# A change to a kernel

A Trainium2 kernel in raw Bass. Each change is traced through the code before it is run; then its result is given, and at the end why.

## The inputs

From the reference program:

~~~python
kernel_name = 'mk_hybrid_d1_jaxref_r8_a47c65'
~~~

The reference program's inputs, by name, type and shape:

~~~text
L0_attn_a_hidden_states: float32 [2, 512, 256]
L0_attn_a_w_qkv: float32 [768, 256]
L0_attn_a_b_qkv: float32 [768]
L0_attn_a_w_out: float32 [256, 256]
L0_attn_a_b_out: float32 [256]
L0_attn_b_q_kernel: float32 [16, 256, 128]
L0_attn_b_kv_kernel: float32 [2, 8, 256, 128]
L0_attn_b_out_kernel: float32 [16, 128, 256]
L0_attn_b_q_norm_scale: float32 [128]
L0_attn_b_k_norm_scale: float32 [128]
L0_ffn_wg_router: float32 [32, 256]
L0_ffn_w_gate: float32 [32, 256, 176]
L0_ffn_w_up: float32 [32, 256, 176]
L0_ffn_w_down: float32 [32, 176, 256]
L0_ffn_ws_gate: float32 [256, 352]
L0_ffn_ws_up: float32 [256, 352]
L0_ffn_ws_down: float32 [352, 256]
~~~

## The kernel

This version passes the check below. Parts that the changes do not touch are left out, as marked.

~~~python
from contextlib import ExitStack
import concourse.bass as bass
import numpy as np
from concourse import mybir
ALU = mybir.AluOpType
ACT = mybir.ActivationFunctionType
F32 = mybir.dt.float32
F32R = mybir.dt.float32r
BF16 = mybir.dt.bfloat16
I32 = mybir.dt.int32
U16 = mybir.dt.uint16
U32 = mybir.dt.uint32
X = mybir.AxisListType.X
P = 128
D = 256
DC = D // P
TOK = 1024
TILES = TOK // P
BATCHES = 2
BT = TILES // BATCHES
SEQ = BT * P
E = 32
TOP_K = 6
F_EXP = 176
F_SH = 352
CAP = 2 * (TOK * TOP_K // E)
SLOTS = E * CAP
ST = 2
MAIN = ST * P
assert CAP == MAIN + P
MOST_FULL = min(E, (TOK * TOP_K) // (MAIN + 1))
CLEARED = 16 * (SLOTS // P // (2 * TOP_K) + -(-E // (2 * TOP_K)))
ROUNDS = (MOST_FULL + 7) // 8
F_HALF = F_EXP // 2
GU = 2 * F_EXP
EW = DC * GU + 2 * D
SHT = (F_SH + P - 1) // P
SW = 3 * D
LOGITS, PICKS, PLACES, FULL = range(1, 5)
NOWHERE = 1.0e6
NQ = 16
NKV = 8
HD = 128
WINDOW = 128
QKV_B = (NQ + 2 * NKV) * HD
WB = QKV_B - 4 * HD
CH = 4
K_CHUNKS = NKV // CH
Q_CHUNKS = NQ // CH
CHUNKS = 2 * K_CHUNKS + Q_CHUNKS
T_ORDER = [2, 3, 0, 1, 4, 5]
PLACE = [0, 1, 2, 3, 2, 3]
T_STEP = [3, 4, 4, 5, 6, 7]
SCALE_B = 0.08838834764831845
EPS_LN = 1e-5
EPS_RMS = 1e-6
MASKED = -1e30
OVER = 21504
STEPS_RSQRT = 12
STEPS_A = 2 * BT + STEPS_RSQRT + 2 * BT
STEPS_B = 2 * BT + STEPS_RSQRT + BT * (2 * STEPS_RSQRT + 1) + 3 * NKV * BT
RSQRT_MAGIC = float(0x5F3759DF)
class Steps:
    def __init__(self, engine, sem, base=0):
        self.engine, self.sem, self.base, self.n = engine, sem, base, 0
    def did(self, instruction):
        self.n += 1
        return instruction.then_inc(self.sem, 1)
    def wait(self):
        self.engine.wait_ge(self.sem, self.base + self.n)
def program(nc, x_in, w_qkv_a, b_qkv_a, w_out_a, b_out_a, w_qkv_b, w_out_b, q_scale, k_scale, w_router,
            w_shared, w_gate_up, w_down, identity_in, before_in, rope_in, mask_in, slot_rows, expert_out, out):
    with ExitStack() as ctx:
        def sb(name, shape, dt=F32):
            return ctx.enter_context(nc.sbuf_tensor(name, shape, dt))
        def sem(name):
            return ctx.enter_context(nc.semaphore(name))
# ... lines 78 to 83 left out
        raw = sb("raw", [P, 2, EW])
# ... lines 85 to 87 left out
        before = sb("before", [P, 2, P], BF16)
# ... lines 89 to 105 left out
        def part(start, *shape):
            n = int(np.prod(shape))
            v = over[:, start:start + n]
            names = " ".join(f"d{k}" for k in range(len(shape)))
            if len(shape) > 1:
                v = v.rearrange(f"p ({names}) -> p {names}",
                                **{f"d{k}": s for k, s in enumerate(shape[:-1])})
            return v, start + n
# ... lines 114 to 160 left out
        bank = [ctx.enter_context(nc.psum_tensor(f"bank{k}", [P, 512], F32)) for k in range(8)]
# ... lines 162 to 171 left out
        def phase(prefix, names):
            return {n: sem(f"{prefix}_{n}") for n in names.split()}
# ... lines 174 to 182 left out
        def split(t, n):
            return t.rearrange("p (c n) -> p c n", c=n)
        def rsqrt_step(k, steps, value, eps, scale, n):
# ... lines 186 to 201 left out
            steps.did(op)
        def normalise(steps, first, ready, count=BT):
            tiles = [x_tok[:, bass.ds(first + i, 1), :].rearrange("p o d -> p (o d)") for i in range(count)]
            for i in range(count):
# ... lines 206 to 213 left out
            for i in range(count):
                nc.vector.tensor_scalar(xn[:, i, :], tiles[i], mean_var[:, i, 0:1], rstd[:, 0, i:i + 1],
                                        ALU.subtract, ALU.mult).then_inc(ready, 1)
        def transpose_batch(done):
            for c in range(DC):
                for i in range(BT):
                    last = nc.tensor.transpose(bank[c][:, i * P:(i + 1) * P], xn[:, i, c * P:(c + 1) * P],
                                               identity[:, :])
                last.then_inc(done, 1)
        def matmul3(out, hi, lo, rhs_hi, rhs_lo, start, stop):
            nc.tensor.matmul(out, hi, rhs_lo, start=start, stop=False)
            nc.tensor.matmul(out, lo, rhs_hi, start=False, stop=False)
            return nc.tensor.matmul(out, hi, rhs_hi, start=False, stop=stop)
        wa_hi = halves[:, 0, 0:DC * 3 * D].rearrange("p (c n) -> p c n", c=DC)
        wa_lo = halves[:, 1, 0:DC * 3 * D].rearrange("p (c n) -> p c n", c=DC)
        def wb(k, c, chunk):
            n = CH * HD
            if chunk == CHUNKS - 1:
                return (xT_hi, xT_lo)[k][:, c, SEQ:SEQ + n]
            return halves[:, k, c * WB + chunk * n:c * WB + (chunk + 1) * n]
        def places(n, start, *shape):
            size = int(np.prod(shape))
            return [halves[:, k, start:start + n * size].rearrange("p (k n) -> p k n", k=n) for k in range(2)], \
                start + n * size
        (wf_hi, wf_lo), at = places(2, 0, SW)
        (h_hi, h_lo), at = places(2, at, SEQ)
        (we_hi, we_lo), at = places(2, at, EW)
# ... lines 241 to 243 left out
        def shared_loads(sp, s):
            for j in range(SHT):
                if j >= 2:
                    sp.wait_ge(s["whi"], j - 1)
                    sp.wait_ge(s["wlo"], j - 1)
                sp.dma_start(raw[:, j % 2, 0:SW], w_shared[j]).then_inc((s["raw0"], s["raw1"])[j % 2], 16)
        def expert_traffic(sp, s):
            ins, outs = (s["in0"], s["in1"]), (s["out0"], s["out1"])
            rows_of, out_of = (t.rearrange("(e r) d -> e r d", r=CAP) for t in (slot_rows, expert_out))
            row_view, out_view = (t[:, 0:MAIN, :].rearrange("e (p m) d -> e p (m d)", m=ST)
                                  for t in (rows_of, out_of))
            def gate_up(e, par, early=False):
                if early:
                    sp.wait_ge(s["wlo"], e + 2)
                else:
                    sp.wait_ge(s["ewlo"], e - 1)
                sp.dma_start(raw[:, 1 - par, 0:DC * GU],
                             w_gate_up[bass.ds(e, 1)].rearrange("o p n -> p (o n)")) \
                    .then_inc((s["raw1"], s["raw0"])[par], 16)
            def down(e, par, early=False):
                if not early:
                    sp.wait_ge(s["edlo"], e - 1)
                sp.dma_start(raw[0:F_HALF, 1 - par, DC * GU:EW],
                             w_down[bass.ds(e, 1)].rearrange("o p n -> p (o n)")) \
                    .then_inc((s["dn0"], s["dn1"])[par], 16)
            def rows(e, par, early=False):
                if not early:
                    sp.wait_ge(s["t_mm"], e - 1)
                sp.dma_start(rows_in[:, par].rearrange("p m d -> p (m d)"),
                             row_view[bass.ds(e, 1)].rearrange("o p n -> p (o n)")).then_inc(ins[par], 16)
            def results(e, par):
                sp.wait_ge(s["copied"], ST * e + ST)
                sp.dma_start(out_view[bass.ds(e, 1)].rearrange("o p n -> p (o n)"),
                             rows_out[:, par].rearrange("p m d -> p (m d)")).then_inc(outs[par], 16)
            for e in range(2):
                gate_up(e, e, early=True)
                down(e, e, early=True)
            sp.wait_ge(s["sent"], 16 * TILES * TOP_K)
            for e in range(2):
                rows(e, e, early=True)
            for e in range(2):
                rows(e + 2, e)
                gate_up(e + 2, e)
                if e:
                    results(e - 1, 1 - e)
                down(e + 2, e)
            with sp.Fori(1, E // 2 - 1) as k:
                for par in range(2):
                    e = 2 * k + par
                    rows(e + 2, par)
                    gate_up(e + 2, par)
                    results(e - 1, 1 - par)
                    down(e + 2, par)
            results(E - 3, (E - 3) % 2)
            sp.wait_ge(s["routed"], FULL)
            count = sp.value_load(full_count[0:1, 0:1], min_val=1, max_val=MOST_FULL)
            def load_more(j, first=False):
                for done in (s["edlo"], s["t_mm"]):
                    sp.wait_ge(done, E - 1 if first else j + E)
                e = sp.value_load(full_ids[0:1, bass.ds(j, 1)], min_val=0, max_val=E - 1)
                sp.dma_start(raw[:, 1, 0:DC * GU],
                             w_gate_up[bass.ds(e, 1)].rearrange("o p n -> p (o n)")).then_inc(s["raw1"], 16)
                sp.dma_start(raw[0:F_HALF, 1, DC * GU:EW],
                             w_down[bass.ds(e, 1)].rearrange("o p n -> p (o n)")).then_inc(s["dn0"], 16)
                sp.dma_start(rows_in[:, 0, 0, :], rows_of[bass.ds(e, 1), MAIN:CAP, :]
                             .rearrange("o p d -> p (o d)")).then_inc(s["in0"], 16)
                return e
            load_more(0, first=True)
            for e in range(E - 2, E):
                results(e, e % 2)
            with sp.Fori(0, count) as j:
                e = sp.value_load(full_ids[0:1, bass.ds(j, 1)], min_val=0, max_val=E - 1)
                load_more(j + 1)
                sp.wait_ge(s["copied"], j + (ST * E + 1))
                sp.dma_start(out_of[bass.ds(e, 1), MAIN:CAP, :].rearrange("o p d -> p (o d)"),
                             rows_out[:, 0, 0, :]).then_inc(s["out0"], 16)
        @block.sync
        def _(sp):
            xv = x_in.rearrange("(b i p) d -> b p i d", b=BATCHES, p=P)
            for b in range(BATCHES):
                sp.dma_start(x_tok[:, b * BT:(b + 1) * BT, :], xv[b]).then_inc(x_loaded, 16)
            sp.dma_start(identity[:, :], identity_in).then_inc(const_loaded, 16)
            sp.dma_start(w_raw_a[:, :, :], w_qkv_a.rearrange("(c p) n -> p c n", p=P)).then_inc(wa_loaded, 16)
            sp.dma_start(b_qkv_sb[:, :], b_qkv_a).then_inc(wa_loaded, 16)
            sp.dma_start(w_out_a_sb[:, :, :], w_out_a.rearrange("(c p) n -> p c n", p=P)) \
# ... lines 329 to 389 left out
                def scores(q):
                    if q >= 2:
                        pe.wait_ge(a["exp"], BT * b + q - 1)
                    for c in range(DC):
                        last = nc.tensor.matmul(bank[q % 2][:, :], qkT[:, c, q * P:(q + 1) * P],
                                                qkT[:, DC + c, :], start=c == 0, stop=c == DC - 1)
                    last.then_inc(a["s_mm"], 1)
                def probs_transposed(q):
                    pe.wait_ge(a["p"], BT * b + q + 1)
                    if q >= 2:
                        pe.wait_ge(a["pt"], BT * b + q - 1)
                    for k in range(BT):
                        last = nc.tensor.transpose(bank[2 + q % 2][:, k * P:(k + 1) * P],
                                                   p_a[:, q % 2, k * P:(k + 1) * P], identity[:, :])
                    last.then_inc(a["pt_mm"], 1)
# ... lines 405 to 424 left out
        def ffn_pe(pe, s):
# ... lines 426 to 462 left out
            def down(j, h):
                u = 2 * j + h
                pe.wait_ge(s["hhi"], u + 1)
                pe.wait_ge(s["hlo"], u + 1)
                for m in range(DC):
                    w = slice(2 * D + m * P, 2 * D + (m + 1) * P)
                    last = matmul3(bank[2 * h + m][:, :], wf_hi[:, j % 2, w], wf_lo[:, j % 2, w],
                                   h_hi[:, h, :], h_lo[:, h, :], j == 0, j == SHT - 1)
                last.then_inc(s["d_mm"], 1)
# ... lines 472 to 485 left out
            for i in range(TILES):
# ... lines 487 to 493 left out
                if i % 2:
                    last.then_inc(s["yt_mm"], 1)
            def turn_rows(k, par, first=False):
                e = 2 * k + par
                pe.wait_ge((s["in0"], s["in1"])[par], 16 * k + 16)
                if first:
                    pe.wait_ge(s["x"], TILES // 2)
                else:
                    pe.wait_ge(s["tlo"], DC * e)
                for c in range(DC):
                    for m in range(ST):
                        last = nc.tensor.transpose(bank[c][:, m * P:(m + 1) * P],
                                                   rows_in[:, par, m, c * P:(c + 1) * P], identity[:, :])
                last.then_inc(s["t_mm"], 1)
            def gate_up(k, par, m, early):
                e = 2 * k + par
                u = ST * e + m
                v = ST * par + m
                if m == 0:
                    pe.wait_ge(s["whi"], e + SHT + 1)
                    pe.wait_ge(s["ewlo"], e + 1)
                    pe.wait_ge(s["tlo"], DC * e + DC)
                if not (early and v < 2):
# ... lines 517 to 522 left out
                last.then_inc(s["gu_mm"], 1)
            def turn_hidden(u, v, early=False):
                pe.wait_ge(s["h"], u + 1)
                if not (early and v < 2):
                    pe.wait_ge(s["htlo"], u - 1)
                for k in range(2):
                    last = nc.tensor.transpose(bank[4 + v % 2][0:F_HALF, k * P:(k + 1) * P],
                                               h_sb[:, v % 2, k * F_HALF:(k + 1) * F_HALF], identity[:, :])
                last.then_inc(s["ht_mm"], 1)
            def down_rows(e, par, m, u, v, early=False):
                if m == 0:
                    pe.wait_ge(s["dhi"], e + 1)
                    pe.wait_ge(s["edlo"], e + 1)
                pe.wait_ge(s["htlo"], u + 1)
                if not (early and v < 2):
                    pe.wait_ge(s["copied"], u - 1)
                for k in range(2):
                    h = slice(k * P, (k + 1) * P)
                    w = slice(DC * GU + k * D, DC * GU + (k + 1) * D)
                    last = matmul3(bank[6 + v % 2][:, 0:D], he_hi[0:F_HALF, v % 2, h], he_lo[0:F_HALF, v % 2, h],
                                   we_hi[0:F_HALF, par, w], we_lo[0:F_HALF, par, w], k == 0, k == 1)
                last.then_inc(s["dn_mm"], 1)
            def pair(k, early=False, end=False):
                for v in range(2 * ST):
                    par, m = v // ST, v % ST
                    u = 2 * ST * k + v
                    gate_up(k, par, m, early)
                    if m == 0 and not (end and par):
                        turn_rows(k + par, 1 - par)
                    if not (early and v < 1):
                        turn_hidden(u - 1, (v - 1) % (2 * ST), early)
                    if not (early and v < 2):
                        w = (v - 2) % (2 * ST)
                        down_rows((u - 2 - w % ST) // ST if early else 2 * k + (v - 2) // ST, w // ST, w % ST,
                                  u - 2, w, early)
# ... lines 558 to 567 left out
            with pe.Fori(0, count) as j:
                pe.wait_ge(s["in0"], 16 * j + 16 * (E // 2 + 1))
                pe.wait_ge(s["tlo"], DC * j + DC * E)
                for c in range(DC):
                    last = nc.tensor.transpose(bank[c][:, 0:P], rows_in[:, 0, 0, c * P:(c + 1) * P],
                                               identity[:, :])
                last.then_inc(s["t_mm"], 1)
                pe.wait_ge(s["whi"], j + (E + SHT + 1))
                pe.wait_ge(s["ewlo"], j + (E + 1))
                pe.wait_ge(s["tlo"], DC * j + DC * (E + 1))
                pe.wait_ge(s["h"], j + ST * E)
# ... lines 579 to 588 left out
                last.then_inc(s["ht_mm"], 1)
                pe.wait_ge(s["edlo"], j + (E + 1))
                pe.wait_ge(s["htlo"], j + (ST * E + 1))
                pe.wait_ge(s["copied"], j + ST * E)
                for k in range(2):
                    h, w = slice(k * P, (k + 1) * P), slice(DC * GU + k * D, DC * GU + (k + 1) * D)
                    last = matmul3(bank[6][:, 0:D], he_hi[0:F_HALF, 0, h], he_lo[0:F_HALF, 0, h],
                                   we_hi[0:F_HALF, 0, w], we_lo[0:F_HALF, 0, w], k == 0, k == 1)
                last.then_inc(s["dn_mm"], 1)
        def attention_b_pe(pe):
            pe.wait_ge(bb["whi"], 2 * DC)
            pe.wait_ge(bb["wlo"], 2 * DC)
            pe.wait_ge(wb_loaded, 32)
            with pe.Fori(0, BATCHES) as b:
# ... lines 603 to 606 left out
                def project(i, c):
                    n = CHUNKS * i + c
                    if n >= 2:
                        prev = CHUNKS * ((n - 2) // CHUNKS), (n - 2) % CHUNKS
                        if prev[1] < K_CHUNKS + Q_CHUNKS:
                            done = (K_CHUNKS + Q_CHUNKS) * (prev[0] // CHUNKS) + prev[1] + 1
                            pe.wait_ge(bb["sq"], (K_CHUNKS + Q_CHUNKS) * BT * b + done)
                            pe.wait_ge(bb["rotated"], (K_CHUNKS + Q_CHUNKS) * BT * b + done)
                        else:
                            pe.wait_ge(bb["v"], K_CHUNKS * BT * b + K_CHUNKS * (prev[0] // CHUNKS)
# ... lines 617 to 622 left out
                def transposed(i, m):
# ... lines 624 to 631 left out
                    for k in range(CH):
                        last = nc.tensor.transpose(bank[2][:, k * P:(k + 1) * P], roped[PLACE[c]][:, k, :],
                                                   identity[:, :])
                    last.then_inc(bb["t_mm"], 1)
                def scores(i, g):
                    n = NKV * i + g
# ... lines 638 to 648 left out
                def probs_transposed(i, g):
                    n = NKV * i + g
                    base = NKV * BT * b
                    pe.wait_ge(bb["p"], base + n + 1)
                    if n >= 1:
                        pe.wait_ge(bb["pt"], base + n)
                    for k in range(2) if i else (1,):
                        for h in range(2):
                            last = nc.tensor.transpose(bank[3][:, (2 * k + h) * P:(2 * k + h + 1) * P],
                                                       p_b[:, n % 2, h, k * P:(k + 1) * P], identity[:, :])
                    last.then_inc(bb["pt_mm"], 1)
# ... lines 660 to 672 left out
                def project_out(i, g):
                    pe.wait_ge(bb["e"], NKV * (BT * b + i) + g + 1)
                    if g == 0 and i:
                        pe.wait_ge(bb["x"], BT * b + i)
                    for h in range(2 * g, 2 * g + 2):
                        last = nc.tensor.matmul(bank[4][:, 0:D], encT[:, h, :], w_out_b_sb[:, h, :],
                                                start=h == 0, stop=h == NQ - 1)
                    last.then_inc(bb["o_mm"], 1)
# ... lines 681 to 706 left out
        def _(pe):
            attention_a_pe(pe)
            ffn_pe(pe, f[0])
            attention_b_pe(pe)
            ffn_pe(pe, f[1])
# ... lines 712 to 722 left out
                def exponentials(q):
                    act.wait_ge(a["max"], BT * b + q + 1)
                    if q >= 2:
                        act.wait_ge(a["pt_mm"], BT * b + q - 1)
                    nc.scalar.activation(p_a[:, q % 2, :], bank[q % 2][:, :], ACT.Exp, bias=nb[:, q, 0:1],
                                         scale=1.0 / 16.0, accum_out=lsum[:, q, 0:1]).then_inc(a["exp"], 1)
                def copy_probs(q):
                    act.wait_ge(a["pt_mm"], BT * b + q + 1)
                    nc.scalar.activation(pT_a[:, :, q * P:(q + 1) * P], split(bank[2 + q % 2][:, :], BT),
                                         ACT.Copy).then_inc(a["pt"], 1)
# ... lines 733 to 741 left out
        def ffn_act(act, s):
# ... lines 743 to 747 left out
            def shared_weights(j):
                act.wait_ge((s["raw0"], s["raw1"])[j % 2], 16 * (j // 2) + 16)
                if j >= 2:
                    act.wait_ge(s["d_mm"], 2 * (j - 1))
                nc.scalar.activation(wf_hi[:, j % 2, :], raw[:, j % 2, 0:SW], ACT.Copy).then_inc(s["whi"], 1)
# ... lines 753 to 772 left out
            def split_gate_up(k, par, early=False):
                act.wait_ge((s["raw1"], s["raw0"])[par], 16 * k + (32, 48)[par])
                if not early:
                    act.wait_ge(s["gu_mm"], ST * (2 * k + par) - ST)
                nc.scalar.activation(we_hi[:, par, 0:DC * GU], raw[:, 1 - par, 0:DC * GU], ACT.Copy) \
                    .then_inc(s["whi"], 1)
            def split_down(k, par, early=False):
                act.wait_ge((s["dn0"], s["dn1"])[par], 16 * k + 16)
                if not early:
                    act.wait_ge(s["dn_mm"], ST * (2 * k + par) - ST)
                nc.scalar.activation(we_hi[0:F_HALF, par, DC * GU:EW], raw[0:F_HALF, 1 - par, DC * GU:EW],
                                     ACT.Copy).then_inc(s["dhi"], 1)
            def split_rows(k, par, early=False):
                e = 2 * k + par
                act.wait_ge(s["t_mm"], e + 1)
                if not early:
                    act.wait_ge(s["gu_mm"], ST * e - ST)
                for c in range(DC):
                    nc.scalar.activation(xe_hi[:, par, c * MAIN:(c + 1) * MAIN], bank[c][:, 0:MAIN], ACT.Copy) \
                        .then_inc(s["thi"], 1)
            def silu(u, v, early=False):
                act.wait_ge(s["gu_mm"], u + 1)
                if not (early and v < 2):
                    act.wait_ge(s["h"], u - 1)
                nc.scalar.activation(gate_sb[:, v % 2, :], bank[2 + v % 2][:, 0:F_EXP], ACT.Silu) \
                    .then_inc(s["gate"], 1)
            def split_hidden(u, v, early=False):
                act.wait_ge(s["ht_mm"], u + 1)
                if not (early and v < 2):
                    act.wait_ge(s["dn_mm"], u - 1)
                nc.scalar.activation(he_hi[0:F_HALF, v % 2, :], bank[4 + v % 2][0:F_HALF, 0:2 * P], ACT.Copy) \
                    .then_inc(s["hthi"], 1)
            def copy_result(k, u, v, early=False):
                act.wait_ge(s["dn_mm"], u + 1)
                if v % ST == 0 and not early:
                    act.wait_ge((s["out0"], s["out1"])[v // ST], 16 * k)
                nc.scalar.activation(rows_out[:, v // ST, v % ST, :], bank[6 + v % 2][:, 0:D], ACT.Copy) \
                    .then_inc(s["copied"], 1)
            def pair(k, early=False, end=False, behind=0):
                for v in range(2 * ST):
                    par, m = v // ST, v % ST
                    u = 2 * ST * k + v
                    if m == 0 and not (end and par):
                        split_gate_up(k + par, 1 - par, early and par == 0)
                    silu(u, v, early)
                    if m == 0 and not (end and par):
                        split_rows(k + par, 1 - par, early and par == 0)
                    if not (early and v < 1):
                        split_hidden(u - 1, (v - 1) % (2 * ST), early)
                    if not (early and v < 2):
                        copy_result(k if v >= 2 else k - 1, u - 2, (v - 2) % (2 * ST), early or (behind and v < 2))
                    if m == 1 and not (end and par):
                        split_down(k + par, 1 - par, early and par == 0)
# ... lines 826 to 838 left out
            with act.Fori(0, count) as j:
                act.wait_ge(s["raw1"], 16 * j + 16 * (E // 2 + 2))
                nc.scalar.activation(we_hi[:, 0, 0:DC * GU], raw[:, 1, 0:DC * GU], ACT.Copy) \
                    .then_inc(s["whi"], 1)
                act.wait_ge(s["t_mm"], j + (E + 1))
                for c in range(DC):
                    nc.scalar.activation(xe_hi[:, 0, c * MAIN:c * MAIN + P], bank[c][:, 0:P], ACT.Copy) \
                        .then_inc(s["thi"], 1)
                act.wait_ge(s["dn0"], 16 * j + 16 * (E // 2 + 1))
                nc.scalar.activation(we_hi[0:F_HALF, 0, DC * GU:EW], raw[0:F_HALF, 1, DC * GU:EW], ACT.Copy) \
                    .then_inc(s["dhi"], 1)
                act.wait_ge(s["gu_mm"], j + (ST * E + 1))
                nc.scalar.activation(gate_sb[:, 0, :], bank[2][:, 0:F_EXP], ACT.Silu).then_inc(s["gate"], 1)
                act.wait_ge(s["ht_mm"], j + (ST * E + 1))
                nc.scalar.activation(he_hi[0:F_HALF, 0, :], bank[4][0:F_HALF, 0:2 * P], ACT.Copy) \
                    .then_inc(s["hthi"], 1)
                act.wait_ge(s["dn_mm"], j + (ST * E + 1))
                act.wait_ge(s["out0"], 16 * j + 16 * (E // 2))
                nc.scalar.activation(rows_out[:, 0, 0, :], bank[6][:, 0:D], ACT.Copy).then_inc(s["copied"], 1)
        def attention_b_act(act):
# ... lines 859 to 864 left out
            with act.Fori(0, BATCHES) as b:
# ... lines 866 to 868 left out
                def square(i, c):
                    act.wait_ge(bb["proj"], CHUNKS * (BT * b + i) + c + 1)
                    src = bank[c % 2][:, :]
                    if c < K_CHUNKS + Q_CHUNKS:
                        n = (K_CHUNKS + Q_CHUNKS) * i + c
                        if n >= 2:
                            act.wait_ge(bb["sum"], (K_CHUNKS + Q_CHUNKS) * BT * b + n - 1)
                        nc.scalar.activation(squares[:, c % 2, :], src, ACT.Square).then_inc(bb["sq"], 1)
                    else:
                        k = (c - K_CHUNKS - Q_CHUNKS) * CH * HD
                        nc.scalar.activation(v_b[:, i % 3, k:k + CH * HD], src, ACT.Copy).then_inc(bb["v"], 1)
                def copy_transposed(i, m):
                    c = T_ORDER[m]
                    act.wait_ge(bb["t_mm"], (K_CHUNKS + Q_CHUNKS) * (BT * b + i) + m + 1)
                    if c < K_CHUNKS:
                        dst = kT[:, i % 3, c * CH:(c + 1) * CH, :]
                    else:
                        dst = qT[:, i % 2, (c - K_CHUNKS) * CH:(c - K_CHUNKS + 1) * CH, :]
                    nc.scalar.activation(dst, split(bank[2][:, :], CH), ACT.Copy).then_inc(bb["t"], 1)
                def exponentials(i, g):
                    n = NKV * i + g
                    keys = slice(0 if i else P, 2 * P)
                    act.wait_ge(bb["max"], NKV * BT * b + n + 1)
                    if n >= 2:
                        act.wait_ge(bb["pt_mm"], NKV * BT * b + n - 1)
                    for h in range(2):
                        last = nc.scalar.activation(p_b[:, n % 2, h, keys], s_b[:, n % 2, h, keys], ACT.Exp,
                                                    bias=nb[:, n % 4, h:h + 1],
                                                    scale=rqs[:, i % 2, 2 * g + h:2 * g + h + 1],
                                                    accum_out=lsum[:, n % 4, h:h + 1])
                    last.then_inc(bb["exp"], 1)
                def copy_probs(i, g):
                    n = NKV * i + g
                    act.wait_ge(bb["pt_mm"], NKV * BT * b + n + 1)
                    if n >= 2:
                        act.wait_ge(bb["e_mm"], NKV * BT * b + n - 1)
                    k = slice(0 if i else 1, 2)
                    nc.scalar.activation(pT_b[:, n % 2, k, :], split(bank[3][:, :], 2)[:, k, :],
                                         ACT.Copy).then_inc(bb["pt"], 1)
                def copy_encoded(i, g):
                    act.wait_ge(bb["e_mm"], NKV * (BT * b + i) + g + 1)
                    if i:
                        act.wait_ge(bb["o_mm"], NKV * (BT * b + i - 1) + g + 1)
                    nc.scalar.activation(encT[:, 2 * g:2 * g + 2, :], split(bank[7][:, 0:D], 2),
                                         ACT.Copy).then_inc(bb["e"], 1)
# ... lines 914 to 935 left out
        def _(act):
            attention_a_act(act)
            ffn_act(act, f[0])
            attention_b_act(act)
            ffn_act(act, f[1])
        def spread(t, n):
            return t.unsqueeze(2).to_broadcast([P, t.shape[1], n])
        def attention_a_dve(dve):
            dve.wait_ge(a["whi"], 1)
            nc.vector.tensor_tensor(wa_lo, w_raw_a, wa_hi.bitcast(F32), ALU.subtract).then_inc(a["wlo"], 1)
            dve.wait_ge(x_loaded, 16 * BATCHES)
            with dve.Fori(0, BATCHES) as b:
                steps = Steps(dve, a["step"], b * STEPS_A)
                normalise(steps, BT * b, a["xn"])
                for c in range(DC):
                    dve.wait_ge(a["xhi"], DC * b + c + 1)
                    nc.vector.tensor_tensor(xT_lo[:, c, 0:SEQ], bank[c][:, :], xT_hi[:, c, 0:SEQ].bitcast(F32),
                                            ALU.subtract).then_inc(a["xlo"], 1)
                for k in range(2):
                    dve.wait_ge(a["v_mm"], 2 * b + k + 1)
                    nc.vector.tensor_copy(v_a[:, 2 * k:2 * k + 2, :], split(bank[6 + k][:, :], 2)) \
                        .then_inc(a["v"], 1)
                def maximum(q):
                    dve.wait_ge(a["s_mm"], BT * b + q + 1)
                    steps.did(nc.vector.reduce_max(mx[:, q, 0:1], bank[q % 2][:, :], axis=X))
                    steps.wait()
                    nc.vector.tensor_scalar(nb[:, q, 0:1], mx[:, q, 0:1], -1.0 / 16.0, None, ALU.mult) \
                        .then_inc(a["max"], 1)
                def probabilities(q):
                    dve.wait_ge(a["exp"], BT * b + q + 1)
                    steps.did(nc.vector.reciprocal(rl[:, q, 0:1], lsum[:, q, 0:1]))
                    steps.wait()
                    nc.vector.tensor_scalar(p_a[:, q % 2, :], p_a[:, q % 2, :], rl[:, q, 0:1], None, ALU.mult) \
                        .then_inc(a["p"], 1)
# ... lines 970 to 980 left out
        def add_experts(dve, s, steps, i, picks):
            dve.wait_ge((s["got0"], s["got1"])[i % 2], 16 * TOP_K * (i // 2 + 1))
            for k in range(TOP_K):
                op = nc.vector.scalar_tensor_tensor(x_tok[:, i, :], picks[:, k, :], slot_gate[:, i, k:k + 1],
                                                    x_tok[:, i, :], ALU.mult, ALU.add)
                if k < TOP_K - 1:
                    steps.did(op)
                    steps.wait()
            op.then_inc(s["x2"], 1)
        def ffn_dve(dve, s, x_ready, x_count, tiles, between=None):
# ... lines 991 to 993 left out
            for hb in range(BATCHES):
                for c in range(DC):
                    dve.wait_ge(s["xhi"], DC * hb + c + 1)
                    tok = slice(hb * SEQ, (hb + 1) * SEQ)
                    nc.vector.tensor_tensor(xT_lo[:, c, tok], bank[2 * hb + c][:, :],
                                            xT_hi[:, c, tok].bitcast(F32), ALU.subtract).then_inc(s["xlo"], 1)
            dve.wait_ge(s["route_mm"], 1)
            logits = split(bank[6][:, 0:TILES * E], TILES)
# ... lines 1002 to 1005 left out
            def shared_weights(j):
                dve.wait_ge(s["whi"], j + 1)
                nc.vector.tensor_tensor(wf_lo[:, j % 2, :], raw[:, j % 2, 0:SW],
                                        wf_hi[:, j % 2, :].bitcast(F32), ALU.subtract).then_inc(s["wlo"], 1)
            shared_weights(0)
            dve.wait_ge(s["exp"], 1)
# ... lines 1012 to 1097 left out
            for u in range(2 * SHT):
# ... lines 1099 to 1108 left out
                nc.vector.tensor_tensor(h_lo[:, h, :], hid[:, h, :], h_hi[:, h, :].bitcast(F32),
                                        ALU.subtract).then_inc(s["hlo"], 1)
                if h == 0 and 1 <= j < SHT - 1:
                    shared_weights(j + 1)
# ... lines 1113 to 1115 left out
                    .then_inc(s["y1"], 1)
            for k in range(TILES // 2):
                dve.wait_ge(s["yt_mm"], k + 1)
                xt = x_tok[:, 2 * k:2 * k + 2, :]
                nc.vector.tensor_tensor(xt, xt, split(bank[4 + k][:, :], 2), ALU.add).then_inc(s["x"], 1)
            def split_rows(k, par, early=False):
                e = 2 * k + par
                if not early:
                    dve.wait_ge(s["gu_mm"], ST * e - ST)
                for c in range(DC):
                    x = slice(c * MAIN, (c + 1) * MAIN)
                    dve.wait_ge(s["thi"], DC * e + c + 1)
                    nc.vector.tensor_tensor(xe_lo[:, par, x], bank[c][:, 0:MAIN], xe_hi[:, par, x].bitcast(F32),
                                            ALU.subtract).then_inc(s["tlo"], 1)
            def hidden(u, v, early=False):
                dve.wait_ge(s["gate"], u + 1)
                if not (early and v < 2):
                    dve.wait_ge(s["ht_mm"], u - 1)
                nc.vector.tensor_tensor(h_sb[:, v % 2, :], gate_sb[:, v % 2, :], bank[2 + v % 2][:, F_EXP:GU],
                                        ALU.mult).then_inc(s["h"], 1)
            def split_hidden(u, v, early=False):
                dve.wait_ge(s["hthi"], u + 1)
                if not (early and v < 2):
                    dve.wait_ge(s["dn_mm"], u - 1)
                nc.vector.tensor_tensor(he_lo[0:F_HALF, v % 2, :], bank[4 + v % 2][0:F_HALF, 0:2 * P],
                                        he_hi[0:F_HALF, v % 2, :].bitcast(F32), ALU.subtract) \
                    .then_inc(s["htlo"], 1)
            def pair(k, early=False, end=False):
                for v in range(2 * ST):
                    par, m = v // ST, v % ST
                    u = 2 * ST * k + v
                    hidden(u, v, early)
                    if m == 0 and not (end and par):
                        split_rows(k + par, 1 - par, early and par == 0)
                    if not (early and v < 1):
                        split_hidden(u - 1, (v - 1) % (2 * ST), early)
            split_rows(0, 0, early=True)
            pair(0, early=True)
            with dve.Fori(1, E // 2 - 1) as k:
                pair(k)
            pair(E // 2 - 1, end=True)
            split_hidden(ST * E - 1, 2 * ST - 1)
            count = dve.value_load(full_count[0:1, 0:1], min_val=1, max_val=MOST_FULL)
            with dve.Fori(0, count) as j:
                for c in range(DC):
                    x = slice(c * MAIN, c * MAIN + P)
                    dve.wait_ge(s["thi"], DC * j + (DC * E + c + 1))
                    nc.vector.tensor_tensor(xe_lo[:, 0, x], bank[c][:, 0:P], xe_hi[:, 0, x].bitcast(F32),
                                            ALU.subtract).then_inc(s["tlo"], 1)
                dve.wait_ge(s["gate"], j + (ST * E + 1))
                nc.vector.tensor_tensor(h_sb[:, 0, :], gate_sb[:, 0, :], bank[2][:, F_EXP:GU], ALU.mult) \
                    .then_inc(s["h"], 1)
                dve.wait_ge(s["hthi"], j + (ST * E + 1))
                nc.vector.tensor_tensor(he_lo[0:F_HALF, 0, :], bank[4][0:F_HALF, 0:2 * P],
                                        he_hi[0:F_HALF, 0, :].bitcast(F32), ALU.subtract) \
                    .then_inc(s["htlo"], 1)
            steps.wait()
            for i in range(tiles):
                add_experts(dve, s, steps, i, picks[:, i % 2])
                if between and i < DC:
                    between(i)
        def split_weights_b(c):
            w_raw = split(w_raw_b, DC)
            nc.vector.wait_ge(bb["whi"], 2 * c + 2)
            part_hi = halves[:, 0, c * WB:(c + 1) * WB]
            nc.vector.tensor_tensor(halves[:, 1, c * WB:(c + 1) * WB], w_raw[:, c, 0:WB],
                                    part_hi.bitcast(F32), ALU.subtract).then_inc(bb["wlo"], 1)
            nc.vector.tensor_tensor(wb(1, c, CHUNKS - 1), w_raw[:, c, WB:QKV_B],
                                    wb(0, c, CHUNKS - 1).bitcast(F32), ALU.subtract).then_inc(bb["wlo"], 1)
        def attention_b_dve(dve):
            dve.wait_ge(bb["tab"], 4)
            KQ = K_CHUNKS + Q_CHUNKS
            with dve.Fori(0, BATCHES) as b:
                steps = Steps(dve, bb["step"], b * STEPS_B)
                dve.wait_ge(f[0]["x2"], BT * b + BT)
                normalise(steps, BT * b, bb["xn"])
                for c in range(DC):
                    dve.wait_ge(bb["xhi"], DC * b + c + 1)
                    nc.vector.tensor_tensor(xT_lo[:, c, 0:SEQ], bank[c][:, :], xT_hi[:, c, 0:SEQ].bitcast(F32),
                                            ALU.subtract).then_inc(bb["xlo"], 1)
                def residual(i):
                    dve.wait_ge(bb["o_mm"], NKV * (BT * b + i + 1))
                    xt = x_tok[:, bass.ds(BT * b + i, 1), :].rearrange("p o d -> p (o d)")
                    nc.vector.tensor_tensor(xt, xt, bank[4][:, 0:D], ALU.add).then_inc(bb["x"], 1)
# ... lines 1200 to 1217 left out
                def sums(i, c):
                    dve.wait_ge(bb["sq"], KQ * (BT * b + i) + c + 1)
                    nc.vector.reduce_sum(ss[:, i % 2, c * CH:(c + 1) * CH], split(squares[:, c % 2, :], CH),
                                         axis=X).then_inc(bb["sum"], 1)
# ... lines 1222 to 1237 left out
                def probabilities(i, g, newton):
                    n = NKV * i + g
                    keys = slice(0 if i else P, 2 * P)
                    dve.wait_ge(bb["exp"], NKV * BT * b + n + 1)
                    steps.did(nc.vector.reciprocal(rl[:, n % 4, :], lsum[:, n % 4, :]))
                    newton()
                    steps.wait()
                    for h in range(2):
                        last = nc.vector.tensor_scalar(p_b[:, n % 2, h, keys], p_b[:, n % 2, h, keys],
                                                       rl[:, n % 4, h:h + 1], None, ALU.mult)
                    last.then_inc(bb["p"], 1)
                    newton()
                class Norms:
                    def __init__(self, i):
                        self.i, self.k, self.keys, self.on = i, 0, True, False
                    def start(self, c):
                        if c in (K_CHUNKS - 1, KQ - 1):
                            self.on, self.k, self.keys = True, 0, c == K_CHUNKS - 1
# ... lines 1256 to 1274 left out
                    def finish(self):
                        while self.on:
                            self.step()
# ... lines 1278 to 1307 left out
        def _(dve):
            attention_a_dve(dve)
            ffn_dve(dve, f[0], a["x"], 2 * BATCHES, BT, split_weights_b)
            attention_b_dve(dve)
            ffn_dve(dve, f[1], bb["x"], TILES, TILES)
        def fetch(s, i, picks):
            for k in range(TOP_K):
                nc.gpsimd.indirect_dma_start(
                    out=picks[:, k, :], out_offset=None, in_=expert_out,
                    in_offset=bass.IndirectOffsetOnAxis(ap=slot_ids[:, i, k:k + 1], axis=0),
                    bounds_check=SLOTS - 1, oob_is_err=False).then_inc((s["got0"], s["got1"])[i % 2], 16)
        def add_late_experts(i, steps):
            nc.gpsimd.wait_ge((f[0]["got0"], f[0]["got1"])[i % 2], 16 * TOP_K * (i // 2 + 1))
            weights = slot_gate[:, i, :].unsqueeze(2).to_broadcast([P, TOP_K, D])
            steps.did(nc.gpsimd.tensor_tensor(late_picks, late_picks, weights, ALU.mult))
            for n, of in ((3, 3), (1, 1), (1, 2)):
                steps.wait()
                steps.did(nc.gpsimd.tensor_tensor(late_picks[:, 0:n, :], late_picks[:, 0:n, :],
                                                  late_picks[:, of:of + n, :], ALU.add))
            steps.wait()
            nc.gpsimd.tensor_tensor(x_tok[:, i, :], x_tok[:, i, :], late_picks[:, 0, :], ALU.add) \
                .then_inc(f[0]["x2"], 1)
        def make_tables(pool):
            pool.wait_ge(rope_loaded, 16 * 7)
            pool.wait_ge(f[0]["hlo"], 2 * SHT)
            for k in range(4):
                nc.gpsimd.tensor_tensor(tables[:, k], rope_raw[:, k % 2],
                                        scales_raw[:, k, :].unsqueeze(1).to_broadcast([P, BT, HD]), ALU.mult) \
                    .then_inc(bb["tab"], 1)
        def ffn_pool(pool, s, tiles, between=None):
            pool.wait_ge(s["routed"], PLACES)
            for i in range(TILES):
                for k in range(TOP_K):
                    nc.gpsimd.indirect_dma_start(
                        out=slot_rows, out_offset=bass.IndirectOffsetOnAxis(ap=slot_ids[:, i, k:k + 1], axis=0),
                        in_=xn[:, i, :], in_offset=None, bounds_check=SLOTS - 1, oob_is_err=False) \
                        .then_inc(s["sent"], 16)
            def split_gate_up(k, par, early=False):
                e = 2 * k + par
                pool.wait_ge(s["whi"], e + SHT + 1)
                if not early:
                    pool.wait_ge(s["gu_mm"], ST * e - ST)
                w = slice(0, DC * GU)
                nc.gpsimd.tensor_tensor(we_lo[:, par, w], raw[:, 1 - par, w], we_hi[:, par, w].bitcast(F32),
                                        ALU.subtract).then_inc(s["ewlo"], 1)
            def split_down(k, par, early=False):
                e = 2 * k + par
                pool.wait_ge(s["dhi"], e + 1)
                if not early:
                    pool.wait_ge(s["dn_mm"], ST * e - ST)
                w = slice(DC * GU, EW)
                nc.gpsimd.tensor_tensor(we_lo[0:F_HALF, par, w], raw[0:F_HALF, 1 - par, w],
                                        we_hi[0:F_HALF, par, w].bitcast(F32), ALU.subtract) \
                    .then_inc(s["edlo"], 1)
            for par in range(2):
                split_gate_up(0, par, early=True)
                split_down(0, par, early=True)
            if between:
                between(pool)
            with pool.Fori(1, E // 2) as k:
                for par in range(2):
                    split_gate_up(k, par)
                    split_down(k, par)
            pool.wait_ge(s["routed"], FULL)
            count = pool.value_load(full_count[0:1, 0:1], min_val=1, max_val=MOST_FULL)
            with pool.Fori(0, count) as j:
                pool.wait_ge(s["whi"], j + (E + SHT + 1))
                pool.wait_ge(s["gu_mm"], j + ST * E)
                w = slice(0, DC * GU)
                nc.gpsimd.tensor_tensor(we_lo[:, 0, w], raw[:, 1, w], we_hi[:, 0, w].bitcast(F32),
                                        ALU.subtract).then_inc(s["ewlo"], 1)
                pool.wait_ge(s["dhi"], j + (E + 1))
                pool.wait_ge(s["dn_mm"], j + ST * E)
                w = slice(DC * GU, EW)
                nc.gpsimd.tensor_tensor(we_lo[0:F_HALF, 0, w], raw[0:F_HALF, 1, w],
                                        we_hi[0:F_HALF, 0, w].bitcast(F32), ALU.subtract).then_inc(s["edlo"], 1)
            pool.wait_ge(s["raw1"], 16 * count + 16 * (E // 2 + 2))
            pool.wait_ge(s["dn0"], 16 * count + 16 * (E // 2 + 1))
            pool.wait_ge(s["in0"], 16 * count + 16 * (E // 2 + 1))
            pool.wait_ge(s["out1"], 16 * (E // 2))
            pool.wait_ge(s["out0"], 16 * count + 16 * (E // 2))
            for i in range(tiles):
                if i >= 2:
                    pool.wait_ge(s["x2"], i - 1)
                fetch(s, i, picks[:, i % 2])
        @block.gpsimd
        def _(pool):
            nc.gpsimd.iota(expert_ids[:, :], pattern=[[1, E]], base=0, channel_multiplier=0,
                           allow_small_or_imprecise_dtypes=True).then_inc(made, 1)
            nc.gpsimd.memset(zeros, 0.0).then_inc(made, 1)
            pool.wait_ge(wo_a_loaded, 32)
            with pool.Fori(0, BATCHES) as b:
                pool.wait_ge(a["xn"], BT * b + BT)
                xt = x_tok[:, bass.ds(BT * b, BT), :]
                nc.gpsimd.tensor_tensor(xt, xt, b_out_sb.unsqueeze(1).to_broadcast([P, BT, D]), ALU.add) \
                    .then_inc(a["bias"], 1)
            pool.wait_ge(cleared, CLEARED)
            ffn_pool(pool, f[0], BT, make_tables)
            KQ = K_CHUNKS + Q_CHUNKS
            steps = Steps(pool, added)
            for b in range(BATCHES):
                for i in range(BT):
                    if b == 0:
                        pool.wait_ge(f[0]["x2"], BT + i if i else BT - 1)
                        fetch(f[0], BT + i, late_picks)
                    for c in range(KQ):
                        n = KQ * (BT * b + i) + c
                        pool.wait_ge(bb["rotated"], n + 1)
                        if c >= 4:
                            pool.wait_ge(bb["t_mm"], KQ * (BT * b + i) + T_ORDER.index(c - 2) + 1)
                        elif i:
                            last = c if c < K_CHUNKS else c + 2
                            pool.wait_ge(bb["t_mm"], KQ * (BT * b + i - 1) + T_ORDER.index(last) + 1)
                        nc.gpsimd.tensor_tensor(roped[PLACE[c]], rope_a[:, c % 2], rope_b[:, c % 2],
                                                ALU.add).then_inc(bb["rot"], 1)
# ... lines 1423 to 1433 left out
def constants():
    one = np.uint16(0x3F80)
    identity = np.eye(P, dtype=np.float32)
    before = np.stack([np.triu(np.full((P, P), one), 1), np.full((P, P), one)], 1)
    frac = np.arange(0, HD, 2, dtype=np.float32) / HD
    angle = np.arange(SEQ, dtype=np.float32)[:, None] / np.float32(10000.0) ** frac
    cos, sin = np.cos(angle), np.sin(angle)
    rope = np.stack([np.concatenate([cos, cos], 1), np.concatenate([-sin, sin], 1)])
    rope = np.ascontiguousarray(rope.reshape(2, BT, P, HD).transpose(2, 0, 1, 3)).astype(np.float32)
    q, s = np.arange(P)[:, None], np.arange(P)[None, :]
    mask = np.stack([np.where(s > q, 0, MASKED), np.where(s <= q, 0, MASKED)], 1).astype(np.float32)
    return identity, before, rope, mask
def kernel(L0_attn_a_hidden_states, L0_attn_a_w_qkv, L0_attn_a_b_qkv, L0_attn_a_w_out, L0_attn_a_b_out,
# ... lines 1447 to 1451 left out
    def arr(t):
        return np.asarray(t)
# ... lines 1454 to 1458 left out
    def hidden_tiles(w):
        w = np.pad(arr(w), ((0, 0), (0, pad)))
        return w.reshape(DC, P, SHT, P).transpose(2, 1, 0, 3).reshape(SHT, P, D)
# ... lines 1462 to 1466 left out
    identity, before, rope, mask = constants()
# ... lines 1468 to 1488 left out
    args = [nc.dram_tensor(n, v.shape, mybir.dt.from_np(v.dtype), kind="ExternalInput").ap()
            for n, v in arrays.items()]
    out = nc.dram_tensor("out_x", (TOK, D), F32, kind="ExternalOutput").ap()
    slot_rows, expert_out = (nc.dram_tensor(n, (SLOTS, D), F32, kind="Internal").ap()
# ... lines 1493 to 1497 left out
~~~

## The check

Each version is built for the chip and then run in the instruction-level simulator with its race detector on. The run must end, and the outputs must be finite and agree with the reference within bounds. A version can fail by a data race, a semaphore race, a deadlock, NaN or inf, wrong values, a read of memory that it has not written, or a refusal by the build. The simulator fills memory that was never written with NaN and refuses most reads of bytes that still belong to an earlier tile.

## Change 1, to the kernel above

~~~diff
--- before.py
+++ after.py
@@ -298,7 +298,7 @@
             sp.wait_ge(s["routed"], FULL)
             count = sp.value_load(full_count[0:1, 0:1], min_val=1, max_val=MOST_FULL)
             def load_more(j, first=False):
-                for done in (s["edlo"], s["t_mm"]):
+                for done in (s["ewlo"], s["edlo"], s["t_mm"]):
                     sp.wait_ge(done, E - 1 if first else j + E)
                 e = sp.value_load(full_ids[0:1, bass.ds(j, 1)], min_val=0, max_val=E - 1)
                 sp.dma_start(raw[:, 1, 0:DC * GU],
@@ -1140,6 +1140,15 @@
                 nc.vector.tensor_tensor(he_lo[0:F_HALF, v % 2, :], bank[4 + v % 2][0:F_HALF, 0:2 * P],
                                         he_hi[0:F_HALF, v % 2, :].bitcast(F32), ALU.subtract) \
                     .then_inc(s["htlo"], 1)
+            def split_down(k, par, early=False):
+                e = 2 * k + par
+                dve.wait_ge(s["dhi"], e + 1)
+                if not early:
+                    dve.wait_ge(s["dn_mm"], ST * e - ST)
+                w = slice(DC * GU, EW)
+                nc.vector.tensor_tensor(we_lo[0:F_HALF, par, w], raw[0:F_HALF, 1 - par, w],
+                                        we_hi[0:F_HALF, par, w].bitcast(F32), ALU.subtract) \
+                    .then_inc(s["edlo"], 1)
             def pair(k, early=False, end=False):
                 for v in range(2 * ST):
                     par, m = v // ST, v % ST
@@ -1149,7 +1158,10 @@
                         split_rows(k + par, 1 - par, early and par == 0)
                     if not (early and v < 1):
                         split_hidden(u - 1, (v - 1) % (2 * ST), early)
+                    if m == 1 and not (end and par):
+                        split_down(k + par, 1 - par, early and par == 0)
             split_rows(0, 0, early=True)
+            split_down(0, 0, early=True)
             pair(0, early=True)
             with dve.Fori(1, E // 2 - 1) as k:
                 pair(k)
@@ -1162,6 +1174,10 @@
                     dve.wait_ge(s["thi"], DC * j + (DC * E + c + 1))
                     nc.vector.tensor_tensor(xe_lo[:, 0, x], bank[c][:, 0:P], xe_hi[:, 0, x].bitcast(F32),
                                             ALU.subtract).then_inc(s["tlo"], 1)
+                w = slice(DC * GU, EW)
+                dve.wait_ge(s["dhi"], j + (E + 1))
+                nc.vector.tensor_tensor(we_lo[0:F_HALF, 0, w], raw[0:F_HALF, 1, w],
+                                        we_hi[0:F_HALF, 0, w].bitcast(F32), ALU.subtract).then_inc(s["edlo"], 1)
                 dve.wait_ge(s["gate"], j + (ST * E + 1))
                 nc.vector.tensor_tensor(h_sb[:, 0, :], gate_sb[:, 0, :], bank[2][:, F_EXP:GU], ALU.mult) \
                     .then_inc(s["h"], 1)
@@ -1350,24 +1366,13 @@
                 w = slice(0, DC * GU)
                 nc.gpsimd.tensor_tensor(we_lo[:, par, w], raw[:, 1 - par, w], we_hi[:, par, w].bitcast(F32),
                                         ALU.subtract).then_inc(s["ewlo"], 1)
-            def split_down(k, par, early=False):
-                e = 2 * k + par
-                pool.wait_ge(s["dhi"], e + 1)
-                if not early:
-                    pool.wait_ge(s["dn_mm"], ST * e - ST)
-                w = slice(DC * GU, EW)
-                nc.gpsimd.tensor_tensor(we_lo[0:F_HALF, par, w], raw[0:F_HALF, 1 - par, w],
-                                        we_hi[0:F_HALF, par, w].bitcast(F32), ALU.subtract) \
-                    .then_inc(s["edlo"], 1)
             for par in range(2):
                 split_gate_up(0, par, early=True)
-                split_down(0, par, early=True)
             if between:
                 between(pool)
             with pool.Fori(1, E // 2) as k:
                 for par in range(2):
                     split_gate_up(k, par)
-                    split_down(k, par)
             pool.wait_ge(s["routed"], FULL)
             count = pool.value_load(full_count[0:1, 0:1], min_val=1, max_val=MOST_FULL)
             with pool.Fori(0, count) as j:
@@ -1376,16 +1381,11 @@
                 w = slice(0, DC * GU)
                 nc.gpsimd.tensor_tensor(we_lo[:, 0, w], raw[:, 1, w], we_hi[:, 0, w].bitcast(F32),
                                         ALU.subtract).then_inc(s["ewlo"], 1)
-                pool.wait_ge(s["dhi"], j + (E + 1))
-                pool.wait_ge(s["dn_mm"], j + ST * E)
-                w = slice(DC * GU, EW)
-                nc.gpsimd.tensor_tensor(we_lo[0:F_HALF, 0, w], raw[0:F_HALF, 1, w],
-                                        we_hi[0:F_HALF, 0, w].bitcast(F32), ALU.subtract).then_inc(s["edlo"], 1)
             pool.wait_ge(s["raw1"], 16 * count + 16 * (E // 2 + 2))
             pool.wait_ge(s["dn0"], 16 * count + 16 * (E // 2 + 1))
             pool.wait_ge(s["in0"], 16 * count + 16 * (E // 2 + 1))
+            pool.wait_ge(s["out0"], 16 * count + 16 * (E // 2))
             pool.wait_ge(s["out1"], 16 * (E // 2))
-            pool.wait_ge(s["out0"], 16 * count + 16 * (E // 2))
             for i in range(tiles):
                 if i >= 2:
                     pool.wait_ge(s["x2"], i - 1)
~~~

### Trace

1. The diff in order.
 - `load_more`: its wait list gains `s["ewlo"]` beside `edlo` and `t_mm`.
 - `ffn_dve`: a new `split_down` reads `raw[0:F_HALF, 1 - par, 704:1216]` and `we_hi`, writes `we_lo`, increments `edlo`, and waits on `dhi` and `dn_mm`.
 - DVE `pair`: calls it at m == 1; one call `split_down(0, 0, early=True)` precedes `pair(0)`.
 - DVE late loop: gains the same subtraction behind `dhi`, with no `dn_mm` wait.
 - Pool: loses `split_down`, its two calls, and the late block with its `dhi` and `dn_mm` waits.
 - Pool tail: `out0` is awaited before `out1`.

2. Does each expert get exactly one lo half? The early call makes expert 0. In pair k, v=1 calls `split_down(k, 1)`, expert 2k+1, and v=3 calls `split_down(k + 1, 0)`, expert 2k+2. Pair 0 gives 1 and 2; pair 7 gives 15 and 16; pair 14 gives 29 and 30; pair 15 with `end` gives 31 only. That is 32 increments of `edlo`, in expert order, and late trip j makes it E+j+1. PE's `edlo >= e + 1` and `j + (E + 1)` therefore keep their meaning. DVE is the only remaining writer of `edlo`, so two engines do not meet one threshold.

3. Operands. Both inputs and the output are SBUF, start at partition 0 and hold 88 partitions by 512 columns. The VectorE warning in the Trainium skill about two SBUF inputs in different start quadrants does not apply. The types are those of DVE's own `shared_weights` subtraction. No allocation is added.

4. Is `we_lo` overwritten while PE still reads it? Slot par last served expert e-2, units 2e-4 and 2e-3. The wait `dn_mm >= 2e - 2` covers units 0..2e-3. For e=2 it is 2, for e=16 it is 30, for e=31 it is 60. Experts 0 and 1 skip it, as the slot is first used in this phase; DVE has by then waited in `split_rows(0, 0)` on `thi`, which follows ACT's `t_mm` wait, which follows PE's earlier matmuls. The Trainium skill states that MATMULs complete in program order, so the previous phase's reads of `halves` are finished.

5. Late trips without the removed `dn_mm` wait. For j=0, slot 0 last served expert 30, units 60 and 61. DVE's `split_hidden(ST * E - 1, ...)` waits `dn_mm >= 62` before the loop, which covers both. For j=1, the previous reader is PE's late unit 64. ACT at the end of trip 0 waits `dn_mm >= 65`, then in trip 1 increments `dhi` to 34, and DVE waits for 34 before writing. A middle or last trip j has ACT waiting `j + 64` before making `dhi` j+33. The order travels through ACT's semaphore, so the missing line is covered.

6. Can SP reload `raw` under a reader? `down(e)` waits `edlo >= e - 1`, now DVE's count, meaning experts 0..e-2 are split. `gate_up(e)` waits for Pool's `ewlo`. Columns 0:704 and 704:1216 are disjoint. The `hi` readers finish first, since `lo` waits on `whi` or `dhi`.
 In `load_more`, `edlo` alone used to imply `ewlo` because both came from Pool in order; that implication is gone. The added entry replaces it: the first load needs `ewlo`, `edlo` and `t_mm` at 31, so expert 30 has left `raw[:, 1]`; `load_more(j + 1)` needs j+33, so late trip j is done. Expert 31 uses `raw[:, 0]`.

7. DMA semaphores. Another increment of `dn0` is issued only after `edlo` from the expert two back, which followed ACT's wait on its `dn0` value. `raw1` is similarly behind `ewlo`, including late loads because of the new entry. Two loads in flight on one counter do not arise, so the Trainium skill's hazard of one semaphore shared by concurrent DMAs is absent.

8. Does DVE, now blocking on `dhi`, close a cycle? Take expert e at DVE step u=2e-1.
 - `dn_mm >= 2e-2` needs PE's `down_rows` of unit u-2, at PE step u. That needs `htlo` u-1, produced by DVE at step u-1. `turn_hidden(u - 1)` before it needs `h` u, also from step u-1.
 - `dhi >= e+1` needs ACT's `split_down` at ACT step u, after `split_hidden(u-1)` and `copy_result(u-2)`, with the same `dn_mm` bound and the weight DMA.
 - SP's `down(e)` follows `results(e - 3)`, needing `copied >= 2e-4`, at ACT step 2e-3, and `edlo >= e-1`, at DVE step 2e-5.
 All producers are earlier steps, or earlier within the same step.

9. First trips with numbers. Expert 1 at v=1 is early and needs `dhi` 2 only, whose load has no `edlo` wait. Expert 2 at v=3 needs `dn_mm` 2: unit 1 is multiplied at PE step 3, needing `htlo` 2 from DVE step 2, and `edlo` 1. Its load needs `edlo` 1 and `ewlo` 1. Expert 3 at u=5 needs a load after `results(0)`, `copied` 2, which ACT reaches at its step 3. Last, expert 31 at u=61 needs `copied` 58, at ACT step 59. No cycle appears.

10. The early call before `pair(0)` needs `dhi` 1. ACT's first split lies in left-out lines (part of `ffn_act`). The printed `pair` calls only supply experts 1 onward, so expert 0's is not printed; its operands come from SP's early load, independent of DVE's later work, as far as the printed waits show. Left-out lines of PE `gate_up` are likewise not guessed at.

11. Late-loop order: ACT issues `dhi` before it waits `gu_mm` for silu; DVE waits `thi`, then `dhi`, then `gate`, in the same order. PE's gate multiplication needs `tlo` and Pool's `ewlo`, while `edlo` is needed only later. SP's next load waits on completed splits and precedes its `copied` wait without being needed for it.

12. Pool's end: does `fetch` still follow the last down split, now on DVE? The extra `load_more(count)` waits `edlo >= count + 32` before its `dn0` load, and Pool waits for that load. `out0` before `out1` is only a conjunction of waits reordered. `make_tables` loses no printed wait it relied on: it keeps `rope_loaded` and `hlo`. Where `picks` and `w_raw_b` lie, and the loads of the latter, are left out.

13. The riskiest access is the late write of `we_lo` without `dn_mm`, closed by DVE's earlier wait for 62 and then by ACT's `dn_mm` wait ahead of `dhi`. The lost Pool ordering on `raw` is closed by `ewlo` in `load_more`. No printed line leaves a fault, so the forecast is a pass, with residual doubt on left-out loads and aliases.

Verdict before the run: it passes the check (chance of passing: 90 in 100).

### Result

The version passed the check.

## Why change 1 passed

A near version failed with a data race:

~~~text
RaceCondition: Single-core race (core 0)
WRITE(raw) without proper synchronization with prior op READ(raw) which is Pool instruction #94, but this WRITE is only synchronized with Pool instructions through #93. The current op is SDMA packets on HWDGE queue of SP (qSPDynamicHW) engines 0,1,2,3,4,5,6,7,8,9,10,11,12,13,14,15 (#164 on engine 0).
Prior Instruction I-7457 :  PL TensorTensor wait:S[f0_gu_mm]>=R[Pool_tmp_7454] out=[dt.float32r@halves_set+9728:[[14336, 128], [1, 704]]] in=[dt.float32@raw_set+1216:[[2432, 128], [1, 704]], dt.float32@halves_set+2560:[[14336, 128], [1, 704]]] op=AluOpType.subtract  update:S[f0_ewlo]++1
[cut]
~~~

From that version to this one:

~~~diff
--- before.py
+++ after.py
@@ -299,5 +299,5 @@
             count = sp.value_load(full_count[0:1, 0:1], min_val=1, max_val=MOST_FULL)
             def load_more(j, first=False):
-                for done in (s["edlo"], s["t_mm"]):
+                for done in (s["ewlo"], s["edlo"], s["t_mm"]):
                     sp.wait_ge(done, E - 1 if first else j + E)
                 e = sp.value_load(full_ids[0:1, bass.ds(j, 1)], min_val=0, max_val=E - 1)
@@ -1385,6 +1385,6 @@
             pool.wait_ge(s["dn0"], 16 * count + 16 * (E // 2 + 1))
             pool.wait_ge(s["in0"], 16 * count + 16 * (E // 2 + 1))
+            pool.wait_ge(s["out0"], 16 * count + 16 * (E // 2))
             pool.wait_ge(s["out1"], 16 * (E // 2))
-            pool.wait_ge(s["out0"], 16 * count + 16 * (E // 2))
             for i in range(tiles):
                 if i >= 2:
~~~

The easiest place to break is SP's `load_more`, which refills `raw[:, 1, 0:DC * GU]`. Before the change Pool issued `split_gate_up` and then `split_down` for each expert, so waiting on `edlo` also covered Pool's `ewlo` read. Now DVE increments `edlo`, and nothing in DVE's split waits for Pool's `ewlo` read of the same expert. `t_mm` does not help either: at 31 it means expert 30's rows were turned, after PE waited only for `ewlo` 30.

The line that holds is `for done in (s["ewlo"], s["edlo"], s["t_mm"])`. The first load needs 31 of each, so expert 30 has left slot 1; `load_more(j + 1)` needs j + 33, so late trip j has too.

The near version lacked `s["ewlo"]` there. Its message names a Pool subtract reading `raw_set+1216` for 704 columns, updating `f0_ewlo`, against an SP DMA write. That is `raw[:, 1, 0:704]`. The SP queue's other gate loads in this phase wait on `ewlo`, except those of experts 0 and 1, which wait on `wlo` and come before Pool's reads of what they load. Down loads write other columns, and on SP only the wait list of `load_more` differs between the two versions, so the writer is likely a gate load of `load_more`. The message does not say whether the first or a later one.

The rule comes from the code and message: a refill must be ordered after the reads of every engine that reads the buffer, here by a direct wait or through another semaphore, as ACT's reads of `raw` are ordered through `ewlo` and `edlo`. The `out0`/`out1` swap reorders two waits that are both required.

The trace in hindsight. The forecast was right. Step 6 decided it: it saw that `edlo` no longer implies `ewlo`, and recounted 31 for the first load and j + 33 for later ones. The near version's message confirms that reasoning. Step 5's late chain also recounts: 62 before trip 0, then ACT's 65 before `dhi` reaches 34.

Step 10 rests on left-out lines for ACT's first split, and step 12 leaves the places of `picks` and `w_raw_b` open. The pass settles these for the simulator and the inputs run; the chip was not run.

To carry over. When one of two in-order producers moves to another engine, list each wait that relied on its semaphore to cover the other's reads. Check that the refill of the shared buffer now waits on both, first load and looped loads alike.
